# Start-up order of the filter network's first layers, and a separate routine for the first in-projection product

A Trainium2 kernel in raw Bass, reviewed for correctness before it was run.

## The reference

~~~python
import numpy as np
import jax
import jax.numpy as jnp
def _softmax(x, axis=-1):
    return jax.nn.softmax(x, axis=axis)
def _gelu(x):
    return jax.nn.gelu(x, approximate=True)
def _silu(x):
    return jax.nn.silu(x)
def _sigmoid(x):
    return jax.nn.sigmoid(x)
def _layernorm(x, axis=-1, eps=1e-05):
    m = jnp.mean(x, axis=axis, keepdims=True)
    v = jnp.var(x, axis=axis, keepdims=True)
    return (x - m) / jnp.sqrt(v + eps)
def _scatter_add(tgt, idx, src, axis=0):
    return tgt.at[idx].add(src)
def _segment_sum(src, seg, n):
    return jax.ops.segment_sum(src, seg, n)
kernel_name = 'mk_seq_postln_d1_jaxref_r4_62a1d0'
def setup_inputs(seed: int=0):
    np.random.seed(seed)
    _w = jnp.asarray
    def _L0_attn_setup():
        import jax, jax.numpy as jnp
        import numpy as np
        import math
        B = 2
        D_MODEL = 512
        L_MAX = 1024
        FILTER_ORDER = 64
        EMB_DIM = 3
        SHORT_K = 3
        def _pos_emb(L):
            t = jnp.linspace(0.0, 1.0, L)[:, None]
            t_resc = jnp.linspace(0.0, L - 1.0, L)
            w = 2.0 * math.pi * t_resc / L
            bands = (EMB_DIM - 1) // 2
            f = jnp.linspace(0.0001, bands - 1.0, bands)
            ang = f[None, :] * w[:, None]
            z = jnp.concatenate([t, jnp.cos(ang), -jnp.sin(ang)], axis=-1)
            return (z, t)
        def _filter_k(L, w0, b0, freq, w1, b1, w2, b2, w3):
            z, t = _pos_emb(L)
            h = jnp.sin(freq * (z @ w0.T + b0))
            h = jnp.sin(freq * (h @ w1.T + b1))
            h = jnp.sin(freq * (h @ w2.T + b2))
            h = h @ w3.T
            max_decay = math.log(0.01) / 0.3
            min_decay = math.log(0.01) / 1.5
            deltas = jnp.linspace(min_decay, max_decay, h.shape[-1])
            decay = jnp.exp(-t * jnp.abs(deltas)[None, :])
            return (h * decay).T
        def _fftconv(u, k, bias):
            L = u.shape[-1]
            n = 2 * L
            k_f = jnp.fft.rfft(k, n=n) / n
            u_f = jnp.fft.rfft(u, n=n)
            y = jnp.fft.irfft(u_f * k_f, n=n, norm='forward')[..., :L]
            return y + u * bias[:, None]
        key = jax.random.key(seed)
        ks = jax.random.split(key, 16)
        D = D_MODEL
        def n(k, shape, scale=0.02):
            return jax.random.normal(k, shape, dtype=jnp.float32) * scale
        return {'x': jax.random.normal(ks[0], (B, L_MAX, D), dtype=jnp.float32), 'in_proj_w': n(ks[1], (3 * D, D)), 'in_proj_b': n(ks[2], (3 * D,)), 'short_w': n(ks[3], (3 * D, 1, SHORT_K), 0.3), 'short_b': n(ks[4], (3 * D,), 0.1), 'mlp_w0': n(ks[5], (FILTER_ORDER, EMB_DIM), 0.5), 'mlp_b0': n(ks[6], (FILTER_ORDER,), 0.5), 'sin_freq': jnp.ones((1, FILTER_ORDER), dtype=jnp.float32), 'mlp_w1': n(ks[7], (FILTER_ORDER, FILTER_ORDER), 0.1), 'mlp_b1': n(ks[8], (FILTER_ORDER,), 0.1), 'mlp_w2': n(ks[9], (FILTER_ORDER, FILTER_ORDER), 0.1), 'mlp_b2': n(ks[10], (FILTER_ORDER,), 0.1), 'mlp_w3': n(ks[11], (D, FILTER_ORDER), 0.1), 'filter_bias': jax.random.normal(ks[12], (D,), dtype=jnp.float32), 'out_proj_w': n(ks[13], (D, D)), 'out_proj_b': n(ks[14], (D,))}
    _L0_attn_in = _L0_attn_setup()
    def _L0_ffn_setup():
        import jax, jax.numpy as jnp
        import numpy as np
        DIM = 512
        HID = 1408
        ZERO_POINT = 128.0
        def _qlinear(x, wq, scale):
            W = (wq.astype(jnp.float32) - ZERO_POINT) * scale[:, None]
            return jnp.einsum('bsd,hd->bsh', x, W)
        key = jax.random.key(seed)
        ks = jax.random.split(key, 7)
        B, S = (4, 512)
        sg = jax.random.uniform(ks[1], (HID,)) * (0.02 / np.sqrt(DIM)) + 0.0001
        su = jax.random.uniform(ks[3], (HID,)) * (0.02 / np.sqrt(DIM)) + 0.0001
        sd = jax.random.uniform(ks[5], (DIM,)) * (0.02 / np.sqrt(HID)) + 0.0001
        return {'x': jax.random.normal(ks[0], (B, S, DIM), dtype=jnp.float32), 'wq_gate': jax.random.randint(ks[2], (HID, DIM), 0, 64, dtype=jnp.int32), 's_gate': sg, 'wq_up': jax.random.randint(ks[4], (HID, DIM), 0, 64, dtype=jnp.int32), 's_up': su, 'wq_down': jax.random.randint(ks[6], (DIM, HID), 0, 64, dtype=jnp.int32), 's_down': sd}
    _L0_ffn_in = _L0_ffn_setup()
    _d = {'L0_attn_x': _L0_attn_in['x'], 'L0_attn_in_proj_w': _L0_attn_in['in_proj_w'], 'L0_attn_in_proj_b': _L0_attn_in['in_proj_b'], 'L0_attn_short_w': _L0_attn_in['short_w'], 'L0_attn_short_b': _L0_attn_in['short_b'], 'L0_attn_mlp_w0': _L0_attn_in['mlp_w0'], 'L0_attn_mlp_b0': _L0_attn_in['mlp_b0'], 'L0_attn_sin_freq': _L0_attn_in['sin_freq'], 'L0_attn_mlp_w1': _L0_attn_in['mlp_w1'], 'L0_attn_mlp_b1': _L0_attn_in['mlp_b1'], 'L0_attn_mlp_w2': _L0_attn_in['mlp_w2'], 'L0_attn_mlp_b2': _L0_attn_in['mlp_b2'], 'L0_attn_mlp_w3': _L0_attn_in['mlp_w3'], 'L0_attn_filter_bias': _L0_attn_in['filter_bias'], 'L0_attn_out_proj_w': _L0_attn_in['out_proj_w'], 'L0_attn_out_proj_b': _L0_attn_in['out_proj_b'], 'L0_ffn_wq_gate': _L0_ffn_in['wq_gate'], 'L0_ffn_s_gate': _L0_ffn_in['s_gate'], 'L0_ffn_wq_up': _L0_ffn_in['wq_up'], 'L0_ffn_s_up': _L0_ffn_in['s_up'], 'L0_ffn_wq_down': _L0_ffn_in['wq_down'], 'L0_ffn_s_down': _L0_ffn_in['s_down']}
    _x0 = _d['L0_attn_x']
    _d['L0_attn_x'] = jax.random.normal(jax.random.fold_in(jax.random.key(seed), 1), (8, 512, 512), dtype=_x0.dtype)
    del _x0
    return _d
def reference(L0_attn_x, L0_attn_in_proj_w, L0_attn_in_proj_b, L0_attn_short_w, L0_attn_short_b, L0_attn_mlp_w0, L0_attn_mlp_b0, L0_attn_sin_freq, L0_attn_mlp_w1, L0_attn_mlp_b1, L0_attn_mlp_w2, L0_attn_mlp_b2, L0_attn_mlp_w3, L0_attn_filter_bias, L0_attn_out_proj_w, L0_attn_out_proj_b, L0_ffn_wq_gate, L0_ffn_s_gate, L0_ffn_wq_up, L0_ffn_s_up, L0_ffn_wq_down, L0_ffn_s_down):
    def _L0_attn_ref(x, in_proj_w, in_proj_b, short_w, short_b, mlp_w0, mlp_b0, sin_freq, mlp_w1, mlp_b1, mlp_w2, mlp_b2, mlp_w3, filter_bias, out_proj_w, out_proj_b):
        import jax, jax.numpy as jnp
        import numpy as np
        import math
        B = 2
        D_MODEL = 512
        L_MAX = 1024
        FILTER_ORDER = 64
        EMB_DIM = 3
        SHORT_K = 3
        def _pos_emb(L):
            t = jnp.linspace(0.0, 1.0, L)[:, None]
            t_resc = jnp.linspace(0.0, L - 1.0, L)
            w = 2.0 * math.pi * t_resc / L
            bands = (EMB_DIM - 1) // 2
            f = jnp.linspace(0.0001, bands - 1.0, bands)
            ang = f[None, :] * w[:, None]
            z = jnp.concatenate([t, jnp.cos(ang), -jnp.sin(ang)], axis=-1)
            return (z, t)
        def _filter_k(L, w0, b0, freq, w1, b1, w2, b2, w3):
            z, t = _pos_emb(L)
            h = jnp.sin(freq * (z @ w0.T + b0))
            h = jnp.sin(freq * (h @ w1.T + b1))
            h = jnp.sin(freq * (h @ w2.T + b2))
            h = h @ w3.T
            max_decay = math.log(0.01) / 0.3
            min_decay = math.log(0.01) / 1.5
            deltas = jnp.linspace(min_decay, max_decay, h.shape[-1])
            decay = jnp.exp(-t * jnp.abs(deltas)[None, :])
            return (h * decay).T
        def _fftconv(u, k, bias):
            L = u.shape[-1]
            n = 2 * L
            k_f = jnp.fft.rfft(k, n=n) / n
            u_f = jnp.fft.rfft(u, n=n)
            y = jnp.fft.irfft(u_f * k_f, n=n, norm='forward')[..., :L]
            return y + u * bias[:, None]
        Bn, L, D = x.shape
        u = x @ in_proj_w.T + in_proj_b
        u = jnp.transpose(u, (0, 2, 1))
        uc = jax.lax.conv_general_dilated(u, short_w, window_strides=(1,), padding=[(SHORT_K - 1, SHORT_K - 1)], feature_group_count=3 * D, dimension_numbers=('NCH', 'OIH', 'NCH'))
        uc = uc[..., :L] + short_b[None, :, None]
        x0, x1, v = jnp.split(uc, 3, axis=1)
        k = _filter_k(L, mlp_w0, mlp_b0, sin_freq, mlp_w1, mlp_b1, mlp_w2, mlp_b2, mlp_w3)
        v = v * x1
        v = _fftconv(v, k, filter_bias)
        y = v * x0
        y = jnp.transpose(y, (0, 2, 1))
        return y @ out_proj_w.T + out_proj_b
    def _L0_ffn_ref(x, wq_gate, s_gate, wq_up, s_up, wq_down, s_down):
        import jax, jax.numpy as jnp
        import numpy as np
        DIM = 512
        HID = 1408
        ZERO_POINT = 128.0
        def _qlinear(x, wq, scale):
            W = (wq.astype(jnp.float32) - ZERO_POINT) * scale[:, None]
            return jnp.einsum('bsd,hd->bsh', x, W)
        gate = _qlinear(x, wq_gate, s_gate)
        gate = jax.nn.silu(gate)
        up = _qlinear(x, wq_up, s_up)
        return _qlinear(gate * up, wq_down, s_down)
    x = L0_attn_x
    x = _layernorm(x + _L0_attn_ref(x, L0_attn_in_proj_w, L0_attn_in_proj_b, L0_attn_short_w, L0_attn_short_b, L0_attn_mlp_w0, L0_attn_mlp_b0, L0_attn_sin_freq, L0_attn_mlp_w1, L0_attn_mlp_b1, L0_attn_mlp_w2, L0_attn_mlp_b2, L0_attn_mlp_w3, L0_attn_filter_bias, L0_attn_out_proj_w, L0_attn_out_proj_b), axis=-1)
    x = _layernorm(x + _L0_ffn_ref(x, L0_ffn_wq_gate, L0_ffn_s_gate, L0_ffn_wq_up, L0_ffn_s_up, L0_ffn_wq_down, L0_ffn_s_down), axis=-1)
    return x
_drawn_inputs = setup_inputs
def setup_inputs(seed=0):
    import zlib
    import numpy as np
    out = dict(_drawn_inputs(seed))
    spreads = {'L0_attn_sin_freq': (1.0, 0.6)}
    factors = {'L0_attn_in_proj_b': 8.0,
     'L0_attn_mlp_w0': 2.982,
     'L0_attn_mlp_b1': 8.0,
     'L0_attn_mlp_b2': 8.0,
     'L0_attn_filter_bias': 6.667,
     'L0_attn_out_proj_b': 3.006,
     'L0_ffn_s_gate': 5.956,
     'L0_ffn_s_up': 6.626,
     'L0_ffn_s_down': 3.072}
    for name, (base, spread) in spreads.items():
        noise = np.random.default_rng([zlib.crc32(name.encode()), seed]).standard_normal(out[name].shape)
        drawn = base * np.exp(spread * noise) if base else spread * noise
        out[name] = jnp.asarray(drawn.astype(out[name].dtype))
    for name, factor in factors.items():
        out[name] = (out[name] * factor).astype(out[name].dtype)
    return out
~~~

## The kernel before

This version passed the check below.

Parts that the change does not touch are left out, as marked.

~~~python
from contextlib import ExitStack
import concourse.bass as bass
from concourse import mybir
P = 128
NSEQ, L, D = 8, 512, 512
HID = 1408
TB = L // P
CB = D // P
HB = HID // P
TAPS = 3
ORDER = 64
HALVES = 2 * NSEQ
W = 2 * P
EPS = 1e-5
ZERO_POINT = 128.0
EXPONENT = 0x7F800000
LEAST_SCALE = 2.0 ** -40
HID_SHIFT = 2.0 ** 18
LEAST_SUM = 2.0 ** -60
INTO_RANGE = 2.0 ** -14
STAGES = 12
GROUP_OF_FLOAT = {0: 0, 1: 0, 2: 1, 3: 1, 4: 2, 5: 2, 7: 3, 8: 3, 9: 4, 10: 4, 11: 5, 12: 5}
GROUPS = 6
SETS = ((0,), (1, 2), (3, 4, 5))
LOW_BY_POOL = (4, 5)
V, X1, X0 = 0, 1, 2
COLS = {V: 2, X1: 1, X0: 0}
MAGIC = 12582912.0
TWO_PI = 6.283185307179586
TWO_PI_HI = 6.28125
PI_BELOW = 3.1415925
# ... lines 32 to 37 left out
ALU = mybir.AluOpType
ACT = mybir.ActivationFunctionType
NFLOAT, NCODE, CODE_SLOTS, TEMPS = 17, 35, 5, 4
# ... lines 41 to 45 left out
PAIRS_OF_BEAT = [[(0, 0)], [(0, 1), (0, 2)], [(0, 3)], [(1, 1)], [(1, 2)], [(1, 3)], [(2, 2)], [(2, 3)], [(3, 3)], [], []]
PROJECTION_OF_BEAT = {1: (0, V), 2: (0, X1), 3: (1, V), 4: (1, X1), 5: (0, X0), 6: (1, X0)}
INVERSE_OF_BEAT = {2: 0, 5: 1, 8: 2}
SPECTRUM_OF_BEAT = {0: (0, 1), 3: (2,), 6: (3,)}
LAST = HALVES - 1
BY_DMA = range(1, HALVES - 3)
BY_SQUARES = range(2, NSEQ)
SQUARE = 32
# ... lines 54 to 74 left out
READER = {"ip": "conv", "iv": "y", "op": "ln1", "tv": "vsplit", "xt": "xsplit", "x2t": "x2split", "xs": "xscale"}
# ... lines 76 to 169 left out
STAGE_OF_BEAT = {8: (7, 8, 9, 10, 11, 12), 9: (13, 14, 15, 16)}
SPEC_OF_BEAT = {(0, 6): 0, (0, 7): 1, (0, 8): 2, (1, 0): 3}
# ... lines 172 to 188 left out
FILLING = {
    ("wmax", 5): [("ip", 0, 0, 0)],
    ("wscale", 1): [("ip", 0, 1, 0)],
    ("spec", 1, 0): [("ws", 2)],
    ("spec", 1, 1): [("stage", k) for k in range(7, 11)],
    ("vsplit", 0, 0): [("xmax", 1, tb) for tb in range(TB)],
    ("ip", 0, 1, 1): [("ip", 0, 0, 2)],
# ... lines 196 to 205 left out
    ("z", 0, 1): [("code", 16)],
    ("xt", 1, 1): [("code", 19)],
    ("xsplit", 1, 0): [("code", 20)],
    ("xsplit", 1, 1): [("z", 0, 2)],
    ("acc", 1, 0, 1, 0): [("y", 0, 3)],
    ("acc", 1, 0, 1, 1): [("conv", 2, 0, 0), ("mul", 1, 1, 1, 0), ("acc", 1, 1, 1, 0), ("mul", 1, 1, 1, 1),
# ... lines 212 to 223 left out
    ("hmul", 0, 2): [("mul", 2, 2, 2, 0), ("acc", 2, 2, 2, 0)],
    ("hhi", 0, 2): [("mul", 2, 2, 2, 1), ("acc", 2, 2, 2, 1)],
    ("iv", 2, 1): [("gu", 0, 4)],
    ("hhi", 0, 3): [("ip", 3, 0, 2)],
    ("resload", 1, 1): [("mul", 2, 2, 3, 0)],
    ("resid", 1, 1): [("conv", 3, 0, 2), ("iv", 2, 2)],
    ("conv", 3, 1, 2): [("gu", 0, 6)],
    ("dn", 0, 4): [("y", 2, 2)],
    ("acc", 2, 3, 3, 1): [("op", 1, 1), ("ln1", 1, 1)],
    ("silu", 0, 9): [("tv", 3, 1), ("dn", 0, 8)],
    ("acc", 3, 0, 0, 0): [("vsplit", 3, 1)],
    ("acc", 3, 0, 0, 1): [("gu", 0, 10)],
    ("hlo", 0, 9): [("ip", 4, 0, 0), ("dn", 0, 9), ("conv", 4, 0, 0)],
    ("iv", 2, 3): [("gu", 1, 0)],
    ("acc", 3, 0, 1, 1): [("ip", 4, 0, 1), ("silu", 1, 0), ("hhi", 1, 0)],
    ("hlo", 0, 10): [("hmul", 1, 0)],
    ("acc", 3, 0, 2, 1): [("gu", 1, 1), ("hlo", 1, 0)],
    ("iv", 3, 0): [("conv", 4, 0, 1)],
}
EMPTYING = {
    ("acc", 15, 0, 3, 1): [("ln2", 12, 0), ("x2add", 12, 0)],
    ("hlo", 13, 0): [("mul", 15, 1, 1, 0), ("acc", 15, 1, 1, 0), ("mul", 15, 1, 1, 1), ("acc", 15, 1, 1, 1)],
    ("z", 15, 0): [("gu", 13, 2)],
    ("silu", 13, 8): [("gu", 13, 9)],
    ("ln2", 13, 1): [("stat", LN2, 13, 0)],
    ("hlo", 14, 1): [("gu", 14, 2)],
    ("silu", 14, 2): [("op", 15, 0)],
    ("hlo", 14, 10): [("gu", 15, 0)],
    ("gu", 15, 1): [("gu", 15, 2)],
    ("norm", LN2, 14): [("hlo", 15, 3)],
    ("hlo", 15, 5): [("hmul", 15, 6)],
    ("hhi", 15, 6): [("gu", 15, 7)],
    ("dn", 15, 5): [("dn", 15, 6), ("gu", 15, 8), ("gu", 15, 9), ("dn", 15, 7)],
    ("hhi", 15, 8): [("gu", 15, 10)],
}
def moved(steps, follows):
    out, gone = [], {s for group in follows.values() for s in group}
    for s in steps:
        if s not in gone:
            out += [s, *follows.get(s, ())]
    assert len(out) == len(steps)
    return out
def program():
    steps = [(kind, 0, tb) for tb in range(TB) for kind in ("xt", "xmax")] + [("xs", 0), ("xscale", 0)]
    steps += [("wmax", 0), ("wmax", 1), ("ws", 0), ("net", 0), ("xsplit", 0, 0), ("xsplit", 0, 1), ("wscale", 0)]
    steps += [("xsplit", 0, 2), ("xsplit", 0, 3), ("stage", 0), ("stage", 1), ("turns", 0), ("arg", 0), ("sin", 0), ("bias", )]
    steps += [("wmax", k) for k in range(2, 6)] + [("ws", 1), ("net", 1), ("wtaps", 0), ("wscale", 1)]
    steps += [("stage", 2), ("stage", 3), ("turns", 1), ("arg", 1), ("sin", 1), ("wtaps", 1), ("ws", 2)]
    steps += [("xmax", 1, tb) for tb in range(TB)]
    for n in range(HALVES + 4):
        for beat in range(HB):
            now = beat_steps(n, beat)
            at = next((k for k, s in enumerate(now) if s[0] == "mul"), len(now)) if n in (1, 2) else len(now)
            steps += now[:at] + setup_steps(n, beat) + now[at:]
    return moved(steps, {**FILLING, **EMPTYING})
def count(steps, *kinds):
    return {s: k for k, s in enumerate(s for s in steps if s[0] in kinds)}
def build(nc, x, win, wout, wg, wu, wd, fwd, shifted, inv, decay, z_pos, w0, w1, w2, w3, net_cols, fbias,
          conv_w, conv_cols, gate_cols, up_cols, down_row, out_row, identity, out):
    ctx = ExitStack()
    with ctx:
        def sb(name, shape, dt):
            return ctx.enter_context(nc.sbuf_tensor(name, shape, dt))
        def sem(name):
            return ctx.enter_context(nc.semaphore(name))
        steps = program()
        use = count(steps, "xt", "ip", "tv", "iv", "op", "x2t")
        convs = count(steps, "conv")
        made = count(steps, "mul", "ln2")
        temp = {s: k for k, s in enumerate(s for s in steps if s[0] == "ln2" or s[0] == "mul" and (s[2] or s[4]))}
        win_hi, win_lo = (sb(f"win_{n}", [P, CB, 3 * D], F16) for n in ("hi", "lo"))
        wout_hi, wout_lo = (sb(f"wout_{n}", [P, CB, D], F32R) for n in ("hi", "lo"))
        wg_sb, wu_sb = (sb(f"w{n}_sb", [P, CB, HID], BF16) for n in "gu")
        wd_sb = sb("wd_sb", [P, HB, D], BF16)
        fwd_hi, fwd_lo = (sb(f"fwd_{n}", [P, 2 * P], F32R) for n in ("hi", "lo"))
        inv_sb = sb("inv_sb", [P, 2, P], F32)
        filt = sb("filt", [P, TB, 2, D], F32)
        ident = sb("ident", [P, P], F32)
        down_scale = sb("down_scale", [P, D], F32)
        out_bias = sb("out_bias", [P, D], F32)
        taps = sb("taps", [P, 12, TAPS], F32)
        in_out_bias = sb("in_out_bias", [P, 2, 12], F32)
        conv_bias = sb("conv_bias", [P, TAPS, 12], F32)
        gate_scale, up_scale = (sb(f"{n}_scale", [P, HB], F32) for n in ("gate", "up"))
        gate_power, wd_scale, wd_shift, hid_scale = (sb(n, [P, HB], F32) for n in ("gate_power", "wd_scale", "wd_shift", "hid_scale"))
        net, net_bias = sb("net", [P, 4], F32), sb("net_bias", [P, 3], F32)
        more_stages = sb("more_stages", [P, STAGES - TB, D], F32)
        ones = sb("ones", [P, P], F32)
        x_stat, w_stat = sb("x_stat", [P, 2, TB + 1], F32), sb("w_stat", [P, 3, 2, 3], F32)
        x_inv, x_scale = (sb(f"x_{n}", [P, 2], F32) for n in ("inv", "scale"))
        w_inv, w_scale = (sb(f"w_{n}", [P, 3, 2], F32) for n in ("inv", "scale"))
        taps_w, taps_x = sb("taps_w", [P, 12, TAPS], F32), sb("taps_x", [P, 2, 12, TAPS], F32)
        minus_half = sb("minus_half", [P, 2], F32)
        xstage = sb("xstage", [P, TB, D], F32)
        turned = sb("turned", [P, L], F32)
        xT_hi, xT_lo = (sb(f"xT_{n}", [P, CB, L], F16) for n in ("hi", "lo"))
        cv = sb("cv", [P, 2, L], F32)
        cx1 = sb("cx1", [P, L], F32)
        cx0 = sb("cx0", [P, CB, L], F32)
        vT_hi, vT_lo = (sb(f"vT_{n}", [P, TB, W], F32R) for n in ("hi", "lo"))
        acc = sb("acc", [P, TB, 2, W], F32)
# ... lines 325 to 327 left out
        x2 = sb("x2", [P, TB, D], F32)
        x2T_hi, x2T_lo = (sb(f"x2T_{n}", [P, CB, L], F16) for n in ("hi", "lo"))
        hid = sb("hid", [P, 2, W], F32)
        parts = sb("parts", [P, 2, 2, D], F16)
# ... lines 332 to 335 left out
        gate_up = [ctx.enter_context(nc.psum_tensor(f"gate_up{n}", [P, 2, W], F32)) for n in range(2)]
        down = [ctx.enter_context(nc.psum_tensor(f"down{n}", [P, D], F32)) for n in range(2)]
        spectrum = [ctx.enter_context(nc.psum_tensor(f"spectrum{n}", [P, 2, W], F32)) for n in range(2)]
        bank = [ctx.enter_context(nc.psum_tensor(f"bank{n}", [P, D], F32)) for n in range(2)]
# ... lines 340 to 370 left out
        def flat(ap):
            return ap.rearrange("p a b -> p (a b)")
        def rows(kb):
            return slice(kb * P, (kb + 1) * P)
        floats = []
# ... lines 376 to 424 left out
        def row_sums(s):
            return first_sums[:, :TB + 1] if s == 0 else bank_of(use["iv", 2 * s - 2, 1])[:, W:W + TB + 1]
        def lows(n, t):
            if (n, t) == (0, X0):
                return x0_lo_done, 0
# ... lines 430 to 438 left out
        def last_use(index, k):
            return max((n for n in range(k) if bank_index[n] == index), default=None)
        def read_of(k):
            return bank_read[bank_index[k]], bank_index[:k + 1].count(bank_index[k])
        def row_tile(m, b):
# ... lines 444 to 452 left out
        def x_blocks(s):
            return TB * by_squares(s) + s - by_squares(s)
        def turned_block(kb):
            return xstage[:, kb - 1, :] if kb else turned[:, :]
        def by_dma(m):
# ... lines 458 to 462 left out
        def _(sp):
            def load_x(s, tb):
                if s - 1 in BY_SQUARES:
                    sp.wait_ge(x_lo_done, TB * by_squares(s - 1) + min(tb + 2, TB))
                elif s:
                    sp.wait_ge(bank_ready, use["xt", s - 1, tb] + 1)
                    sp.wait_ge(x_max, TB * (s - 1) + tb + 1)
                if s in BY_SQUARES:
# ... lines 471 to 523 left out
            for kind, *at in steps:
# ... lines 525 to 530 left out
                elif kind == "x2dma":
# ... lines 532 to 536 left out
                    for part, dst, done in ((0, x2T_hi, x2_hi_done), (1, x2T_lo, x2_lo_done)):
                        for b in range(2):
                            sp.wait_ge(done, 2 * (m if part == 0 else by_dma(m)) + b + 1)
                            sp.dma_start_transpose(dst[:, :, rows(pair_block(m, b))], parts[:, b, part, :]).then_inc(x2t_in, 16)
                elif kind == "store":
# ... lines 542 to 566 left out
        def _(act):
            A = nc.scalar.activation
# ... lines 569 to 572 left out
            for k in range(2):
                act.dma_start(net[half_of(k), :], net_cols).then_inc(consts_in, 16)
            for layer, w in ((1, w1), (2, w2)):
                for k in range(2):
# ... lines 577 to 579 left out
            for kind, *at in steps:
                if kind == "stage":
                    k, = at
                    act.wait_ge(staged[k % STAGES], 16 * (k // STAGES) + 16)
                    if k in GROUP_OF_FLOAT:
                        g = GROUP_OF_FLOAT[k]
                        act.wait_ge(w_scaled, 1 + sum(g >= first[0] for first in SETS[1:]))
                        A(floats[k][1], float_slot(k), ACT.Copy, scale=of_group(g, w_scale)).then_inc(stage_hi, 1)
                        if k in LOW_BY_POOL:
                            act.wait_ge(stage_hi, k + 1)
                            A(float_slot(k), float_slot(k), ACT.Copy, scale=of_group(g, w_scale)).then_inc(stage_scaled, 1)
                    else:
                        A(floats[k][1], float_slot(k), ACT.Copy).then_inc(stage_hi, 1)
                elif kind == "turns":
                    layer, = at
# ... lines 595 to 597 left out
                    hidden = filter_banks[0][:, :W].rearrange("p (a b) -> p a b", a=2)
                    A(arg, hidden, ACT.Identity, scale=net[:, 3:4], bias=net_bias[:, layer:layer + 1]).then_inc(net_turn, 1)
                    act.wait_ge(net_turn, 3 * layer + 1)
                    A(turns, arg, ACT.Copy, scale=1.0 / TWO_PI, bias=MAGIC).then_inc(net_turn, 1)
                    act.wait_ge(net_turn, 3 * layer + 2)
                    A(turns, turns, ACT.Copy, bias=-MAGIC).then_inc(net_turn, 1)
                elif kind == "sin":
                    layer, = at
                    act.wait_ge(net_step, 3 * (layer + 1))
                    A(arg, arg, ACT.Sin).then_inc(net_sin, 1)
                elif kind == "spec":
                    d, r = at
                    act.wait_ge(filt_mm, 2 * d + r + 1)
                    A(filt[:, d, r, :], filter_banks[(2 * d + r) % 2], ACT.Copy).then_inc(filt_done, 1)
                elif kind == "code":
# ... lines 613 to 622 left out
                    else:
                        A(dst, slot.bitcast(I32), ACT.Copy, bias=-ZERO_POINT).then_inc(code_done, 1)
                elif kind == "xsplit":
                    s, tb = at
                    act.wait_ge(x_scaled, s + 1)
                    scale = x_scale[:, s % 2:s % 2 + 1]
                    if s in BY_SQUARES:
                        act.wait_ge(x_turned, TB * by_squares(s) + tb + 1)
                        act.wait_ge(bank_ready, use["ip", 2 * s - 1, 1, X0] + 1)
                        A(xT_hi[:, tb, :], turned_block(tb), ACT.Copy, scale=scale).then_inc(x_hi_done, 1)
                    else:
                        k = use["xt", s, tb]
                        act.wait_ge(bank_ready, k + 1)
                        src = bank_of(k).rearrange("p (c t) -> p c t", c=CB)
                        A(xT_hi[:, :, rows(tb)], src, ACT.Copy, scale=scale).then_inc(x_hi_done, 1)
                elif kind == "conv":
                    n, c, t = at
                    q = COLS[t] * CB + 2 * (n % 2) + c
                    k = use["ip", n, c, t]
                    act.wait_ge(bank_ready, k + 1)
                    if t == V and n > 0:
                        act.wait_ge(bank_ready, use["tv", n - 1, 1] + 1)
                    elif t == X1:
                        act.wait_ge(v1_done, 2 * n + c)
# ... lines 647 to 654 left out
                    for a, b in ((0, 1), (1, 2), (2, L)):
                        last = A(dst[:, a:b], bank_of(k)[:, a:b], ACT.Identity, scale=taps_x[:, n // 2 % 2, q, 2:3],
                                 bias=conv_bias[:, min(a, 2), q:q + 1])
                    last.then_inc(tap2_done, 1)
                elif kind == "vsplit":
                    n, jp = at
                    k = use["tv", n, jp]
                    act.wait_ge(bank_ready, k + 1)
                    if n > 0:
                        act.wait_ge(spectrum_ready, TB * (n - 1) + 2 * jp + 2)
                    A(flat(vT_hi[:, 2 * jp:2 * jp + 2, :]), bank_of(k), ACT.Copy).then_inc(v_hi_done, 1)
                elif kind == "z":
                    n, i = at
                    act.wait_ge(*read_of(use["iv", n, i]))
                    s, h = n // 2, n % 2
                    if h == 0 and s > 0:
                        act.wait_ge(bank_ready, use["op", 2 * (s - 1) + i // 2, i % 2] + 1)
                    elif h == 1 and i >= 2:
                        act.wait_ge(bank_ready, use["op", 2 * s, i - 2] + 1)
                    elif h == 1 and s > 0:
                        act.wait_ge(bank_ready, use["op", 2 * s - 1, i] + 1)
                    A(z_of(n, i)[0], cx0[:, 2 * h:2 * h + 2, rows(i)], ACT.Copy).then_inc(z_hi_done, 1)
                elif kind == "norm":
                    w, m = at
                    act.wait_ge(ln_shift[w], m + 1)
                    for b in range(1 if (w, m) == (LN2, LAST) else 2):
                        A(row_tile(m, b), row_tile(m, b), ACT.Identity, scale=rstd[:, w, b:b + 1],
                          bias=shift[:, w, b:b + 1]).then_inc(ln_done[w], 1)
                elif kind == "x2split":
                    m, b = at
                    k = use["x2t", m, b]
                    act.wait_ge(bank_ready, k + 1)
                    if m >= 2:
                        act.wait_ge(gate_up_ready, HB * (m - 1))
# ... lines 689 to 715 left out
        def _(pool):
            G = nc.gpsimd
# ... lines 718 to 721 left out
            pool.wait_ge(consts_in, 80)
            G.tensor_scalar(net_bias[:, :], net[:, 0:3], net[:, 3:4], None, ALU.mult).then_inc(net_biased, 1)
            for kind, *at in steps:
                if kind == "stage":
# ... lines 726 to 730 left out
                    elif k not in GROUP_OF_FLOAT:
                        pool.wait_ge(stage_hi, k + 1)
                        G.tensor_tensor(lo, float_slot(k), f32(hi), ALU.subtract).then_inc(stage_used, 1)
                elif kind == "bias":
                    pool.wait_ge(taps_in, 32)
                    done = 0
                    for row, tap, base in ((0, 2, in_out_bias[:, 1, :]), (1, 1, conv_bias[:, 0, :]), (2, 0, conv_bias[:, 1, :])):
                        G.tensor_tensor(conv_bias[:, row, :], in_out_bias[:, 0, :], taps[:, :, tap], ALU.mult).then_inc(bias_step, 1)
                        pool.wait_ge(bias_step, done + 1)
                        G.tensor_tensor(conv_bias[:, row, :], conv_bias[:, row, :], base, ALU.add).then_inc(bias_step, 1)
                        pool.wait_ge(bias_step, done + 2)
                        done += 2
                elif kind == "v1":
                    n, c = at
                    for which in (V, X1):
                        pool.wait_ge(*read_of(use["ip", n, c, which]))
                    G.tensor_tensor(cv[:, c, :], cv[:, c, :], cx1[:, :], ALU.mult).then_inc(v1_done, 1)
                elif kind == "acc":
# ... lines 749 to 787 left out
        def _(dve):
            Vv = nc.vector
            TT, STT, TS = Vv.tensor_tensor, Vv.scalar_tensor_tensor, Vv.tensor_scalar
# ... lines 791 to 793 left out
            for kind, *at in steps:
# ... lines 795 to 800 left out
                elif kind == "wmax":
# ... lines 802 to 804 left out
                    part = sum(GROUP_OF_FLOAT.get(n) == g for n in range(k))
                    greatest(w_stat[:, COLS[g % 3], g // 3, part:part + 1], flat(float_slot(k))).then_inc(w_max, 1)
                elif kind == "xscale":
                    s, = at
                    least, scale = x_inv[:, s % 2:s % 2 + 1], x_scale[:, s % 2:s % 2 + 1]
                    dve.wait_ge(sums_done, sums_before(s) + 1)
                    if s:
                        dve.wait_ge(bank_ready, use["iv", 2 * s - 2, 1] + 1)
                    Vv.tensor_reduce(least, row_sums(s), axis=mybir.AxisListType.X, op=ALU.add).then_inc(sums_read, 1)
                    dve.wait_ge(sums_read, sums_before(s) + 1)
# ... lines 815 to 832 left out
                elif kind == "stage" and at[0] in GROUP_OF_FLOAT and at[0] not in LOW_BY_POOL:
                    k, = at
                    g = GROUP_OF_FLOAT[k]
                    dve.wait_ge(stage_hi, k + 1)
                    STT(out=floats[k][2], in0=float_slot(k), scalar=of_group(g, w_scale), in1=floats[k][1],
                        op0=ALU.mult, op1=ALU.subtract).then_inc(w_lo_done, 1)
# ... lines 839 to 863 left out
                elif kind == "arg":
                    layer, = at
                    step = 3 * layer
                    dve.wait_ge(net_turn, 3 * layer + 3)
                    STT(out=arg, in0=turns, scalar=-TWO_PI_HI, in1=arg, op0=ALU.mult, op1=ALU.add).then_inc(net_step, 1)
                    dve.wait_ge(net_step, step + 1)
                    STT(out=arg, in0=turns, scalar=TWO_PI_HI - TWO_PI, in1=arg, op0=ALU.mult, op1=ALU.add).then_inc(net_step, 1)
                    dve.wait_ge(net_step, step + 2)
                    TS(arg, arg, PI_BELOW, -PI_BELOW, ALU.min, ALU.max).then_inc(net_step, 1)
                elif kind == "xturn":
                    s, kb = at
                    dve.wait_ge(x_in[kb], 16 * x_blocks(s + 1))
                    done = TB * by_squares(s) + kb
                    if kb:
                        dve.wait_ge(x_turned, done)
                    elif s > BY_SQUARES[0]:
                        dve.wait_ge(x_lo_done, done - TB + 1)
                    Vv.transpose(turned_block(kb), xstage[:, kb, :]).then_inc(x_turned, 1)
                elif kind == "kmm":
                    d, = at
# ... lines 884 to 890 left out
                elif kind == "xsplit":
                    s, tb = at
                    dve.wait_ge(x_hi_done, TB * s + tb + 1)
                    scale = x_scale[:, s % 2:s % 2 + 1]
                    if s in BY_SQUARES:
# ... lines 896 to 921 left out
                elif kind == "mul":
# ... lines 923 to 928 left out
                    if step not in temp:
                        if n:
                            dve.wait_ge(bank_ready, use["iv", n - 1, i] + 1)
                        dst = acc[:, i, :, :]
                    else:
# ... lines 934 to 938 left out
                elif kind == "y":
                    n, i = at
                    h = n % 2
                    k = use["iv", n, i]
                    dve.wait_ge(bank_ready, k + 1)
                    dve.wait_ge(*read_of(use["ip", n, 1, X0]))
                    y = cx0[:, 2 * h:2 * h + 2, rows(i)]
                    sums = bank_of(k)[:, :W].rearrange("p (c t) -> p c t", c=2)
                    TT(y, sums, y, ALU.mult).then_inc(bank_read[bank_index[k]], 1)
                elif kind == "ln1":
                    m, b = at
                    k = use["op", m, b]
                    dve.wait_ge(bank_ready, k + 1)
                    dve.wait_ge(res_biased, 2 * m + b + 1)
                    TT(row_tile(m, b), bank_of(k), row_tile(m, b), ALU.add).then_inc(bank_read[bank_index[k]], 1)
# ... lines 954 to 968 left out
                elif kind == "stat":
                    w, m, b = at
                    if w == LN1:
                        dve.wait_ge(*read_of(use["op", m, b]))
                    elif m == LAST:
                        dve.wait_ge(tail_added, b + 1)
# ... lines 975 to 984 left out
                elif kind == "norm":
                    w, m = at
                    dve.wait_ge(ln_rstd[w], m + 1)
                    STT(out=shift[:, w, :], in0=moments[:, w, :, 0], scalar=-1.0, in1=rstd[:, w, :],
                        op0=ALU.mult, op1=ALU.mult).then_inc(ln_shift[w], 1)
                    if (w, m) == (LN2, LAST):
                        dve.wait_ge(ln_shift[w], m + 1)
                        TS(row_tile(m, 1), row_tile(m, 1), rstd[:, w, 1:2], shift[:, w, 1:2], ALU.mult, ALU.add)\
                            .then_inc(tail_normed, 1)
                elif kind == "x2split":
                    m, b = at
                    k = use["x2t", m, b]
                    dve.wait_ge(x2_hi_done, 2 * m + b + 1)
                    if m == 0:
                        dve.wait_ge(code_done, NCODE)
                    src = bank_of(k).rearrange("p (c t) -> p c t", c=CB)
                    ts = rows(pair_block(m, b))
                    TT(x2T_lo[:, :, ts], src, x2T_hi[:, :, ts], ALU.subtract).then_inc(bank_read[bank_index[k]], 1)
                elif kind == "x2part":
                    m, b = at
                    dve.wait_ge(x2_hi_done, 2 * m + b + 1)
                    TT(parts[:, b, 1, :], row_tile(m, b), parts[:, b, 0, :], ALU.subtract).then_inc(x2_lo_done, 1)
                elif kind == "hmul":
                    m, q = at
                    k = HB * m + q
                    dve.wait_ge(silu_done, k + 1)
                    STT(out=hid[:, k % 2, :], in0=gate_up[k % 2][:, 1, :], scalar=hid_scale[:, q:q + 1], in1=hid[:, k % 2, :],
                        op0=ALU.mult, op1=ALU.mult).then_inc(h_done, 1)
                elif kind == "hlo":
                    m, q = at
                    k = HB * m + q
                    dve.wait_ge(h_hi_done, k + 1)
                    TT(hid_lo[:, k % 2, :], hid[:, k % 2, :], hid_hi[:, k % 2, :], ALU.subtract).then_inc(h_lo_done, 1)
        @block.tensor
        def _(pe):
            mm = nc.tensor.matmul
            def three(out_ap, terms, halfway=None):
                last, n = None, len(terms)
                for k, (ah, al, bh, bl) in enumerate(terms):
                    if halfway and 2 * k == n:
                        pe.wait_ge(*halfway)
                    mm(out_ap, ah, bh, start=k == 0, stop=False)
                    mm(out_ap, ah, bl, start=False, stop=False)
                    last = mm(out_ap, al, bh, start=False, stop=k == n - 1)
                return last
            def free_bank(k):
                last = last_use(bank_index[k], k)
                if last is not None:
                    pe.wait_ge(*read_of(last))
                return bank_of(k)
            for kind, *at in steps:
                if kind == "net":
                    layer, = at
                    if layer == 0:
                        pe.wait_ge(consts_in, 80)
                        for k in range(2):
                            last = mm(filter_banks[0][:, :W], first_w[:, k, :], down_scale[:3, k * W:(k + 1) * W],
                                      start=k == 0, stop=k == 1)
                    else:
                        pe.wait_ge(net_sin, layer)
                        pe.wait_ge(w_in, 64)
                        last = mm(filter_banks[0][:, :W], small_w[:, layer - 1, :], flat(arg), start=True, stop=True)
                    last.then_inc(net_mm, 1)
                elif kind == "kmm":
                    d, = at
                    if d == 0:
                        pe.wait_ge(net_sin, 3)
                        pe.wait_ge(w3_in, 32)
                    if d == TB - 1:
                        pe.wait_ge(sums_read, 3)
                    mm(filter_banks[d], arg[half_of(d // 2), d % 2, :], out_bias[half_of(d // 2), :], start=True, stop=True).then_inc(k_mm, 1)
                elif kind == "spec":
                    d, r = at
                    if d == 0:
                        pe.wait_ge(k_done, TB + 1)
                        pe.wait_ge(decay_in, 16 * (TB + 3))
                    if 2 * d + r >= 2:
                        pe.wait_ge(filt_done, 2 * d + r - 1)
                    dst, cs = filter_banks[(2 * d + r) % 2], rows(r)
                    last = mm(dst, fwd_shifted[:, 0, cs], filter_k[:, d, :], start=True, stop=d == 0)
                    if d:
                        last = mm(dst, fwd_shifted[:, 1, cs], filter_k[:, d - 1, :], start=False, stop=True)
                    last.then_inc(filt_mm, 1)
                elif kind == "ip":
                    n, c, t = at
                    k = use["ip", n, c, t]
                    dst = free_bank(k)
                    if n < 2:
                        done, count_ahead = lows(n, t)
                        pe.wait_ge(done, count_ahead + 1)
                    if n % 2 == 0 and (c, t) == (0, V):
                        if n // 2 in BY_SQUARES:
                            pe.wait_ge(x_lo_done, TB * by_squares(n // 2) + TB)
                        else:
                            pe.wait_ge(*read_of(use["xt", n // 2, TB - 1]))
                    at0 = COLS[t] * D + (2 * (n % 2) + c) * P
                    cs = slice(at0, at0 + P)
                    three(dst[:, :], [(win_hi[:, kb, cs], win_lo[:, kb, cs], xT_hi[:, kb, :], xT_lo[:, kb, :])
                                      for kb in range(CB)], (done, count_ahead + 2) if n < 2 else None)\
                        .then_inc(bank_ready, 1)
                elif kind == "xt":
                    s, tb = at
                    k = use["xt", s, tb]
                    dst = free_bank(k)
                    pe.wait_ge(x_in[tb], 16 * x_blocks(s + 1))
                    if s == 0 and tb == 0:
                        pe.wait_ge(ident_in, 16)
                    for c in range(CB):
                        last = nc.tensor.transpose(dst[:, rows(c)], xstage[:, tb, rows(c)], ident[:, :])
                    last.then_inc(bank_ready, 1)
                elif kind == "xs":
                    s, = at
                    if s:
                        free_bank(use["iv", 2 * s - 2, 1])
                    pe.wait_ge(x_max, TB * (s + 1))
                    mm(row_sums(s), ones[:, :], x_stat[:, s % 2, :], start=True, stop=True).then_inc(sums_done, 1)
                elif kind == "ws":
                    which, = at
                    pe.wait_ge(w_max, (2, 6, 12)[which])
                    if which == 2:
                        pe.wait_ge(k_done, TB)
                    mm(sums_of_set(which), ones[:, :], of_set(which, w_stat), start=True, stop=True).then_inc(sums_done, 1)
                elif kind == "tv":
                    n, jp = at
                    k = use["tv", n, jp]
                    dst = free_bank(k)
                    pe.wait_ge(v1_done, 2 * n + 2)
                    for j in range(2):
                        for c in range(2):
                            last = nc.tensor.transpose(dst[:, (2 * j + c) * P:(2 * j + c + 1) * P], cv[:, c, rows(2 * jp + j)],
                                                       ident[:, :])
                    last.then_inc(bank_ready, 1)
                elif kind == "fw":
                    n, j = at
                    k = TB * n + j
                    pe.wait_ge(*read_of(use["tv", n, j // 2]))
                    if k >= 2:
                        pe.wait_ge(made_done, made["mul", n - (j < 2), (j + 2) % 4, 3, 1] + 1)
# ... lines 1123 to 1126 left out
                    for r in range(2):
                        last = three(spectrum[k % 2][:, r, :], [(fwd_hi[:, rows(r)], fwd_lo[:, rows(r)], vT_hi[:, j, :],
                                                                 vT_lo[:, j, :])])
                    last.then_inc(spectrum_ready, 1)
                elif kind == "iv":
                    n, i = at
# ... lines 1133 to 1137 left out
                    for c in range(2):
                        for r in range(2):
                            last = mm(dst[:, rows(c)], acc[:, i, r, rows(c)], inv_sb[:, r, :], start=r == 0, stop=r == 1)
                    last.then_inc(bank_ready, 1)
                elif kind == "op":
                    m, b = at
# ... lines 1144 to 1150 left out
                    for c in range(CB):
                        hi, lo = z_of(c // 2, tb)
                        terms.append((hi[:, c % 2, :], lo[:, c % 2, :], wout_hi[:, c, :], wout_lo[:, c, :]))
                    three(dst[:, :], terms).then_inc(bank_ready, 1)
                elif kind == "x2t":
                    m, b = at
# ... lines 1157 to 1159 left out
                    for c in range(CB):
                        last = nc.tensor.transpose(dst[:, rows(c)], row_tile(m, b)[:, rows(c)], ident[:, :])
                    last.then_inc(bank_ready, 1)
                elif kind == "gu":
                    m, q = at
# ... lines 1165 to 1167 left out
                    elif q == 0:
                        pe.wait_ge(*read_of(use["x2t", m, 1]))
                    if m == 0 and q in gate_codes:
                        pe.wait_ge(code_done, gate_codes[q])
                    if k >= 2:
                        pe.wait_ge(h_done, k - 1)
                    else:
                        pe.wait_ge(*read_of(last_use(2 + k, wide_uses)))
                    ts = slice((m % 2) * W, (m % 2 + 1) * W)
                    for part, w in enumerate((wg_sb, wu_sb)):
                        dst = gate_up[k % 2][:, part, :]
                        for kb in range(CB):
                            mm(dst, w[:, kb, rows(q)], x2T_hi[:, kb, ts], start=kb == 0, stop=False)
                            last = mm(dst, w[:, kb, rows(q)], x2T_lo[:, kb, ts], start=False, stop=kb == CB - 1)
                    last.then_inc(gate_up_ready, 1)
                elif kind == "dn":
                    m, q = at
# ... lines 1185 to 1190 left out
                    for b in range(2):
                        mm(down[b][:, :], hid_hi[:, k % 2, rows(b)], wd_sb[:, q, :], start=q == 0, stop=False)
                        last = mm(down[b][:, :], hid_lo[:, k % 2, rows(b)], wd_sb[:, q, :], start=False, stop=q == HB - 1)
                        if (m, q, b) == (LAST, HB - 1, 0):
                            last.then_inc(half_down, 1)
                    last.then_inc(down_done, 1)
def shape_constants():
    import numpy as np
# ... lines 1199 to 1231 left out
ORDER_OF_ARGUMENTS = ["x", "win", "wout", "wg", "wu", "wd", "fwd", "shifted", "inv", "decay", "z_pos", "w0", "w1", "w2",
                      "w3", "net_cols", "fbias", "conv_w", "conv_cols", "gate_cols", "up_cols", "down_row", "out_row",
                      "identity"]
def kernel(**inputs):
# ... lines 1236 to 1240 left out
    args = [nc.dram_tensor(f"in_{n}", arrays[n].shape, _mybir.dt.from_np(arrays[n].dtype), kind="ExternalInput").ap()
            for n in ORDER_OF_ARGUMENTS]
    out = nc.dram_tensor("out", (NSEQ * L, D), _mybir.dt.float32, kind="ExternalOutput").ap()
# ... lines 1244 to 1247 left out
~~~

## The change

The change shortens the time before the first convolution. In `program()` `arg 0`, `sin 0` and `net 1` of the filter network move behind the maxima and scale of the second weight set, so VectorE and ScalarE do not stall on `arg` and `sin` while weights wait to be scaled. The very first in-projection product gets its own routine, `first_product`. It issues all high-by-high terms once `xT_hi` and `win_hi` exist, then the terms with `xT_lo`, then those with `win_lo`, so TensorE starts before the low halves are ready.

~~~diff
--- before.py
+++ after.py
@@ -265,11 +265,12 @@
     return out
 def program():
     steps = [(kind, 0, tb) for tb in range(TB) for kind in ("xt", "xmax")] + [("xs", 0), ("xscale", 0)]
     steps += [("wmax", 0), ("wmax", 1), ("ws", 0), ("net", 0), ("xsplit", 0, 0), ("xsplit", 0, 1), ("wscale", 0)]
-    steps += [("xsplit", 0, 2), ("xsplit", 0, 3), ("stage", 0), ("stage", 1), ("turns", 0), ("arg", 0), ("sin", 0), ("bias", )]
-    steps += [("wmax", k) for k in range(2, 6)] + [("ws", 1), ("net", 1), ("wtaps", 0), ("wscale", 1)]
-    steps += [("stage", 2), ("stage", 3), ("turns", 1), ("arg", 1), ("sin", 1), ("wtaps", 1), ("ws", 2)]
+    steps += [("xsplit", 0, 2), ("xsplit", 0, 3), ("stage", 0), ("stage", 1), ("turns", 0), ("bias", )]
+    steps += [("wmax", k) for k in range(2, 6)] + [("ws", 1), ("wtaps", 0), ("wscale", 1)]
+    steps += [("arg", 0), ("stage", 2), ("stage", 3), ("sin", 0), ("net", 1), ("turns", 1), ("arg", 1)]
+    steps += [("sin", 1), ("wtaps", 1), ("ws", 2)]
     steps += [("xmax", 1, tb) for tb in range(TB)]
     for n in range(HALVES + 4):
         for beat in range(HB):
             now = beat_steps(n, beat)
@@ -1026,8 +1027,24 @@
                     mm(out_ap, ah, bh, start=k == 0, stop=False)
                     mm(out_ap, ah, bl, start=False, stop=False)
                     last = mm(out_ap, al, bh, start=False, stop=k == n - 1)
                 return last
+            def first_product(dst):
+                cs = slice(COLS[V] * D, COLS[V] * D + P)
+                pe.wait_ge(x_hi_done, TB)
+                for kb in range(CB):
+                    if kb % 2 == 0:
+                        pe.wait_ge(stage_hi, kb // 2 + 1)
+                    mm(dst[:, :], win_hi[:, kb, cs], xT_hi[:, kb, :], start=kb == 0, stop=False)
+                pe.wait_ge(*read_of(use["xt", 0, TB - 1]))
+                for kb in range(CB):
+                    mm(dst[:, :], win_hi[:, kb, cs], xT_lo[:, kb, :], start=False, stop=False)
+                done, count_ahead = lows(0, V)
+                for kb in range(CB):
+                    if kb % 2 == 0:
+                        pe.wait_ge(done, count_ahead + 1 + kb // 2)
+                    last = mm(dst[:, :], win_lo[:, kb, cs], xT_hi[:, kb, :], start=False, stop=kb == CB - 1)
+                last.then_inc(bank_ready, 1)
             def free_bank(k):
                 last = last_use(bank_index[k], k)
                 if last is not None:
                     pe.wait_ge(*read_of(last))
@@ -1068,8 +1085,11 @@
                 elif kind == "ip":
                     n, c, t = at
                     k = use["ip", n, c, t]
                     dst = free_bank(k)
+                    if (n, c, t) == (0, 0, V):
+                        first_product(dst)
+                        continue
                     if n < 2:
                         done, count_ahead = lows(n, t)
                         pe.wait_ge(done, count_ahead + 1)
                     if n % 2 == 0 and (c, t) == (0, V):
~~~

## The check

The check is the build for the chip, then a run in the instruction-level simulator with its race detector on. The run must end, and the outputs must be finite and agree with the reference within bounds. The ways it can end:

A. it passes
B. a data race: two accesses to the same memory (SBUF, PSUM or DRAM) that nothing orders, a PSUM bank conflict among them
C. a semaphore race: a wait that different increments can meet, or an increment or clear that is not ordered with a wait and can change what the wait sees
D. deadlock or hang: instructions wait on each other for ever, whether the build finds the cycle, the simulator stops, or the run times out
E. NaN or inf turns up in an output or on the way
F. wrong values: finite, but they differ from the reference by more than the check allows
G. a read of memory that was never written or still holds another tile's data, or an access out of bounds
H. the build refuses the kernel: no space, an operand or instruction that the hardware rules do not allow, or a check of the builder such as low-precision accumulation
I. the chip stops the program with an error

## The review, before the run

**Operands of `first_product`.** This place deserves the least trust, because the waits are now split by operand.
- `xT_hi`: ScalarE writes four blocks for `s == 0`, each with `.then_inc(x_hi_done, 1)`. `pe.wait_ge(x_hi_done, TB)` demands all four. Only ScalarE is shown raising this semaphore.
- `win_hi`: stages 0 and 1 are group 0 (V columns, first half). The old code trusted stage 0 for `kb` 0 and 1 and stage 1 for `kb` 2 and 3, through `halfway` at `2 * k == n`. The new waits are `stage_hi` ≥ 1 at `kb == 0` and ≥ 2 at `kb == 2`. ScalarE raises it once per stage in index order, as its own `act.wait_ge(stage_hi, k + 1)` presumes.
- `xT_lo`: `pe.wait_ge(*read_of(use["xt", 0, TB - 1]))` is the wait the old branch used for `n == 0`. VectorE splits block 3 last. Sequence 1 (`n == 2`) relies on the same wait with no `lows` wait, and that code passed.
- `win_lo`: the waits are `count_ahead + 1` at `kb == 0` and `count_ahead + 2` at `kb == 2`, equal to the old pair.

**Columns and terms.** For `n = 0, c = 0`, `at0` is `COLS[V] * D`, so `cs` is the same slice. The 12 products are the same, only reordered. `start` is set at the first, `stop` at the last, and nothing else on TensorE comes between. Rounding changes only through summation order.

**Bank.** `free_bank(k)` still runs before the call, so the bank's previous reader is done before the earlier start. The order of `xt` and `ip` steps is unchanged, so `use` and the bank indices are too. ScalarE has finished with every `xt` bank once `x_hi_done` is 4. VectorE may still be reading a later `xt` bank, but the bank being written has been released. `bank_ready` rises once, and `continue` skips the old body, so every later count holds.

**Order of the steps.** After `moved`, the stretch reads: stages 0 and 1, `turns 0`, `bias`, `wmax 2..5`, `ip(0,0,V)`, `ws 1`, `wtaps 0`, `wscale 1`, `ip(0,1,V)`, `arg 0`, stages 2 and 3, `sin 0`, `net 1`, `turns 1`, `arg 1`, `sin 1`. Each visible dependency points backwards:
- ScalarE stage 2 waits for `w_scaled` ≥ 2, from `wscale 1`. That follows `ws 1`, which needs `w_max` ≥ 6 and the first product. The first product needs only stages 0 and 1.
- `sin 0` needs `net_step` 3 from `arg 0`, which needs `net_turn` 3 from `turns 0`.
- `net 1` needs `net_sin` 1, and `turns 1` follows `sin 0` on ScalarE.

No cycle appears. The step set is unchanged and the anchors `("wmax", 5)` and `("wscale", 1)` remain, so the length assertion in `moved` holds.

**`arg`, `turns` and the hidden-layer bank.** These were already live from `turns 0` to `sin 1`, so delaying `arg 0` does not lengthen their use against other owners. `turns 1` overwrites `turns` after `sin 0` has waited for all three `arg 0` operations. `net 1` overwrites `filter_banks[0]` only after `sin 0`, hence after `turns 0` read it. `ip(0,1,V)` now precedes `net 1`, but it has its own bank guarded by `free_bank`.

**Sum bank.** The order `xs`, `ws 0`, `ws 1` is unchanged. `ws 1` needs `w_max` 6, which VectorE reaches only after `wscale 0` has read its sums. The `sums_done` and `sums_read` counts stay valid.

**VectorE and Pool.** Besides its wait for `net_turn`, `arg` uses only `net_step`, counted by layer. Stage 2's scalar `w_scale` reaches VectorE ordered through ScalarE's `stage_hi`. `bias` keeps its place between stages 1 and 2. The `wtaps` bodies and SP's early steps are not shown, but their relative order with `stage` and `wscale` is kept.

**Build.** There is no new buffer, semaphore, dtype or shape. All operands remain fp16 into an fp32 bank of 512 columns.

Chances: A 0.92, B 0.03, C 0.01, D 0.02, E 0.003, F 0.01, G 0.003, H 0.003, I 0.001.

Forecast: A

## The result

The version passed the check. It also gave the right result on a Trainium2 chip.

## An earlier try

An earlier version of this change deadlocked:

~~~text
DeadlockException: Deadlock detected!
simulate(): machine quiescent with 21 timeline(s) still parked — deadlock:
  core 0 I-2957: parked on SemWait { wait: SyncWait { sync_type: semaphore, id: 162, ant_name: Some("stage_scaled"), wait_mode: sem_ge_imm, wait_value: Some(1), wait_reg: None }, receive_overhead_ns: 35 }
  core 0 I-2959: parked on DeviceAcquire { device: Engine { engine: Pool, component: WAIT_STAGE }, role: OTHER, parts: DeviceParts { mask: 65535, mode: 0 } }
  core 0 I-2961: parked on DeviceAcquire { device: Engine { engine: Pool, component: WAIT_STAGE }, role: OTHER, parts: DeviceParts { mask: 65535, mode: 0 } }
  core 0 I-2963: parked on DeviceAcquire { device: Engine { engine: Pool, component: WAIT_STAGE }, role: OTHER, parts: DeviceParts { mask: 65535, mode: 0 } }
  core 0 I-4337: parked on SemWait { wait: SyncWait { sync_type: semaphore, id: 127, ant_name: Some("w_step"), wait_mode: sem_ge_imm, wait_value: Some(4), wait_reg: None }, receive_overhead_ns: 7 }
  core 0 I-4339: parked on DeviceAcquire { device: Engine { engine: DVE, component: WAIT_STAGE }, role: OTHER, parts: DeviceParts { mask: 65535, mode: 0 } }
[cut]
~~~

From that version to this one:

~~~diff
--- before.py
+++ after.py
@@ -261,20 +261,20 @@
     for s in steps:
         if s not in gone:
             out += [s, *follows.get(s, ())]
     assert len(out) == len(steps)
     return out
 def program():
     steps = [(kind, 0, tb) for tb in range(TB) for kind in ("xt", "xmax")] + [("xs", 0), ("xscale", 0)]
     steps += [("wmax", 0), ("wmax", 1), ("ws", 0), ("net", 0), ("xsplit", 0, 0), ("xsplit", 0, 1), ("wscale", 0)]
     steps += [("xsplit", 0, 2), ("xsplit", 0, 3), ("stage", 0), ("stage", 1), ("turns", 0), ("bias", )]
-    steps += [("wmax", k) for k in range(2, 6)] + [("ws", 1), ("wscale", 1)]
-    steps += [("arg", 0), ("wtaps", 0), ("stage", 2), ("stage", 3), ("sin", 0), ("net", 1), ("turns", 1), ("arg", 1)]
+    steps += [("wmax", k) for k in range(2, 6)] + [("ws", 1), ("wtaps", 0), ("wscale", 1)]
+    steps += [("arg", 0), ("stage", 2), ("stage", 3), ("sin", 0), ("net", 1), ("turns", 1), ("arg", 1)]
     steps += [("sin", 1), ("wtaps", 1), ("ws", 2)]
     steps += [("xmax", 1, tb) for tb in range(TB)]
     for n in range(HALVES + 4):
         for beat in range(HB):
             now = beat_steps(n, beat)
             at = next((k for k, s in enumerate(now) if s[0] == "mul"), len(now)) if n in (1, 2) else len(now)
             steps += now[:at] + setup_steps(n, beat) + now[at:]
     return moved(steps, {**FILLING, **EMPTYING})
 def count(steps, *kinds):
~~~

## Which parts matter

Each of these was run through the same check:

- the change without its part at lines 269 to 271 (from `steps += [("xsplit", 0, 2), ("xsplit", 0, 3), ("stage", 0), ("stage", `) of the kernel before: passed the check
- the change without its part at lines 1072 to 1072 (from `if n < 2:`) of the kernel before: passed the check

## Why

**The earlier try decides where the danger lay.** The only difference between it and this version is the place of `("wtaps", 0)`. The earlier try ran `ws 1`, `wscale 1`, `arg 0`, `wtaps 0`. This version runs `ws 1`, `wtaps 0`, `wscale 1`, `arg 0`.

The kernel before had `arg 0` ahead of `wtaps 0` and passed, so that order alone is harmless. What the earlier try newly did on the scale path was to put `wscale 1` ahead of `wtaps 0`. It ended with an instruction parked on `w_step` at value 4, and the next parked instruction listed waits for VectorE's wait stage. This version restores the old order of the pair and passes.

The likely reading is that `wscale` and `wtaps` count on one semaphore, `w_step`, with values fixed for the order `wtaps 0`, `wscale 1`. The earlier of the two on VectorE would then wait for increments that only a later VectorE instruction gives. The bodies that use `w_step` are left out, so this is inferred. Whether the parked wait belonged to `wscale 1` or to `wtaps 0` is not settled either.

**The Pool wait in that message is a consequence.** `stage_scaled` is raised by ScalarE, first at stage 4, since `LOW_BY_POOL = (4, 5)`. Stage 4 is in group 2 and needs `w_scaled` 2, which in code order comes from the earlier step `wscale 1`. If `wscale 1` was stuck, ScalarE stopped at stage 2, which needs the same value. If `wtaps 0` was stuck, ScalarE stopped at the latest at `sin 1`, whose `arg 1` stands behind it on VectorE. Either way stage 4 is never reached.

**The filter network's steps.** The chain runs `turns 0`, `arg 0`, `sin 0`, `net 1`, `turns 1`, and each visible link is a counted wait:
- `dve.wait_ge(net_turn, 3 * layer + 3)` holds `arg`.
- `act.wait_ge(net_step, 3 * (layer + 1))` holds `sin`.
- `pe.wait_ge(net_sin, layer)` holds `net 1`.

ScalarE now runs stages 2 and 3 before `sin 0`. They need `w_scaled` 2, which needs `ws 1`, which TensorE issues after the first product. Of the stages, that product needs only 0 and 1, so no visible wait points back to `sin 0`.

**The operands of `first_product`.** One `xsplit` writes `xT_hi[:, :, rows(tb)]`, that is every `kb` for one token block. One matmul reads `xT_hi[:, kb, :]`, every token block for one `kb`. So, to cover the first matmul's reads by itself, `pe.wait_ge(x_hi_done, TB)` must ask for all four. A wait of `kb + 1` would not itself have covered three of the blocks that the first matmul reads; their order would have hung on `stage_hi`, raised by a later ScalarE step (not run).

`win_hi` is waited for as `stage_hi` 1 and then 2, and `win_lo` as `count_ahead + 1` and then `+ 2`. The `win_lo` values are those at which the old `three` call began and crossed `halfway`; the waits on `stage_hi` are new. `xT_lo` keeps the old wait, `read_of(use["xt", 0, TB - 1])`.

**Accumulation and counts.** `free_bank(k)` still runs first. Only the first of the twelve matmuls has `start`, only the last has `stop`, and TensorE issues nothing between them. `bank_ready` rises once and `continue` skips the old body. A missing `continue` would have raised it twice and let later waits on `bank_ready` pass one increment early (not run).

**Parts left out.** With either part removed the check still passed, so neither repairs the other. These runs do not show whether either part saves time.

## On a chip

A simulator pass is no proof for a chip; the Trainium skill's page "VectorE: DVE Perf Modes" reports stale reads on silicon between consecutive VectorE instructions with no semaphore, and the `arg` chain carries semaphore waits in its code. Here the version also gave the right result on a Trainium2 chip, which supports the order but says nothing of other runs or speeds.

## The review in hindsight

The forecast was right. The step that bears most on the earlier try was the line on `wtaps` and `wscale`: "their relative order with `stage` and `wscale` is kept". That is exactly the order the earlier try broke and this one restored. The check of `first_product` operand by operand was also sound: it matched the `xT_lo` and `win_lo` waits to those of the old code, tied the new `stage_hi` waits to their stages and noted that the `x_hi_done` wait demands all four `xT_hi` blocks.

One weak point is the weighting. The review said of `first_product` "This place deserves the least trust", yet the earlier try failed through a swap in the step list. The reordered `steps +=` lines deserved at least as much suspicion, since they feed in-order queues on several engines and some of the semaphores counted there belong to bodies that are left out.

## What to carry to other kernels

When a list of steps drives several in-order engines, compare the old and new order of every pair of steps that may count on one semaphore, because a fixed wait value can silently assume that order. In the earlier try, one step standing behind two others (`wtaps 0` behind `wscale 1` and `arg 0`) was enough to deadlock, and moving it back ahead of both cured it. When one wait is split by operand, check which axis the producer fills per increment and which axis the consumer reads per instruction.
